# A change to a kernel

A Trainium2 kernel in raw Bass. Each change is traced through the code before it is run; then its result is given, and at the end why.

## The inputs

From the reference program:

~~~python
kernel_name = 'mk_audio_tower_d1_tok_aud1d1024_r4_793f22'
~~~

The reference program's inputs, by name, type and shape:

~~~text
x: float32 [16, 4000]
L0_tok_W_h: float32 [512, 32]
L0_tok_b_h: float32 [512]
L0_tok_W_o: float32 [256, 512]
L0_tok_b_o: float32 [256]
L0_tok_W_r: float32 [256, 32]
L0_tok_b_r: float32 [256]
L0_attn_W_dq: float32 [256, 64]
L0_attn_W_uq: float32 [64, 256]
L0_attn_W_dkv: float32 [256, 64]
L0_attn_W_uk: float32 [64, 256]
L0_attn_W_uv: float32 [64, 256]
L0_attn_W_o: float32 [256, 256]
L0_ffn_router_w: float32 [256, 8]
L0_ffn_router_b: float32 [8]
L0_ffn_w1: float32 [8, 256, 1024]
L0_ffn_b1: float32 [8, 1024]
L0_ffn_w2: float32 [8, 1024, 256]
L0_ffn_b2: float32 [8, 256]
~~~

## The kernel

This version passes the check below. Parts that the changes do not touch are left out, as marked.

~~~python
from contextlib import ExitStack
import concourse.bass as bass
from concourse import mybir
F32 = mybir.dt.float32
F32R = mybir.dt.float32r
BF16 = mybir.dt.bfloat16
I32 = mybir.dt.int32
U32 = mybir.dt.uint32
ALU = mybir.AluOpType
ACT = mybir.ActivationFunctionType
AX = mybir.AxisListType
B, L = 16, 4000
PATCH = 16
S = L // PATCH
TT = S // 2
NT = B * S // TT
NTOK = B * S
D = 256
DC = D // 128
I = 512
# ... lines 21 to 24 left out
E, F, TOPK = 8, 1024, 2
# ... lines 26 to 30 left out
KX = XT_TERMS + 3
ROWS = 256
# ... lines 33 to 37 left out
def build(nc, x, W_h, b_h, tW_o, b_o, W_r, b_r, W_dq, W_uq, W_dkv, W_uk, W_uv, aW_o,
          router_w, router_b, w1, b1, w2, b2, out):
    with ExitStack() as ctx:
# ... lines 41 to 46 left out
        ps = ctx.enter_context(nc.psum_tensor("ps", [128, 8, 512], F32))
# ... lines 48 to 52 left out
        count = sb("count", [128, E], F32)
# ... lines 54 to 58 left out
def tokenizer(env, ctx):
    nc, ps, ident, identb = env["nc"], env["ps"], env["ident"], env["identb"]
# ... lines 61 to 64 left out
    with ExitStack() as own:
# ... lines 66 to 101 left out
        with nc.Block() as block:
# ... lines 103 to 135 left out
            def _(dve):
                dve.memset(xst[:, :, XT_TERMS:KX], 1.0)
                dve.wait_ge(w_in, 80)
                dve.tensor_reduce(bsum[:, :], win[:, :, PATCH:2 * PATCH], AX.X, ALU.add)
                dve.drain()
                dve.tensor_tensor(bsum[:, :], bsum[:, :], bin_[:, :], ALU.add)
                dve.drain()
                dve.tensor_tensor(bsum[:, IC:NJ], bsum[:, IC:NJ], bout[:, :], ALU.add)
# ... lines 144 to 160 left out
            def _(pe):
                pe.wait_ge(ident_ready, 2)
                pe.wait_ge(won_in, 16)
                for k in range(2):
                    for q in range(4):
                        c, n = 2 * k + q // 2, q % 2
                        mm = pe.transpose(ps[:, 5 + k, q * 128:(q + 1) * 128],
                                          won[:, n, c * 128:(c + 1) * 128], ident[:, :])
                    mm.then_inc(won_ps, 1)
                pe.wait_ge(wst_ready, 1)
                for c in range(NJ):
                    mm = pe.transpose(ps[0:KX, 4, :].bitcast(BF16)[:, c * 128:(c + 1) * 128],
                                      wst[:, c, :], identb[:, :])
                mm.then_inc(wt_ps, 1)
                pe.wait_ge(xst_ready, 1)
                for t in range(NT):
                    mm = pe.transpose(ps[0:KX, t // 8, :].bitcast(BF16)[:, (t % 8) * 128:(t % 8) * 128 + TT],
                                      xst[:, t, :], identb[0:TT, 0:TT])
                    if t % 8 == 7:
                        mm.then_inc(xt_ps, 1)
# ... lines 181 to 185 left out
        with nc.Block() as block:
            @block.sync
            def _(sp):
# ... lines 189 to 195 left out
                def pair(e, first, last):
                    for u in range(2):
                        if not last:
# ... lines 199 to 242 left out
                pair(0, True)
                with dve.Fori(1, E) as e:
                    pair(e, False)
            @block.tensor
            def _(pe):
                def pair(e, first):
                    for u in range(2):
                        for c in range(IC):
                            mm = pe.matmul(ps[:, 2 * u + c // 2, (c % 2) * S:(c % 2 + 1) * S],
                                           wt[:, c * 128:(c + 1) * 128],
                                           xt[:, bass.ds((2 * e + u) * S, S)], start=True, stop=True)
                        mm.then_inc(hid_ps, 1)
                    for u in range(2):
                        if not first:
                            pe.wait_ge(h_ready, 2 * e + u - 1)
                        for t in range(2):
                            o = ps[0:TT, 4 + u, t * D:(t + 1) * D]
                            pe.matmul(o, xt[:, bass.ds((2 * e + u) * S + t * TT, TT)],
                                      wt[:, IC * 128:NJ * 128], start=True, stop=False)
                            if t == 0:
                                pe.wait_ge(hid_ready, 2 * e + u + 1)
                            for c in range(IC):
                                mm = pe.matmul(o, hid[u][:, c, t * TT:(t + 1) * TT], wot[:, c, :],
                                               start=False, stop=c == IC - 1)
                        mm.then_inc(h_ps, 1)
                        pe.nop().then_inc(hid_used, 1)
                pair(0, True)
                with pe.Fori(1, E) as e:
                    pair(e, False)
def attention(env):
    nc, ps, ident, identb, sem = env["nc"], env["ps"], env["ident"], env["identb"], env["sem"]
    W_dq, W_uq, W_dkv, W_uk, W_uv, aW_o = (env[k] for k in ("W_dq", "W_uq", "W_dkv", "W_uk", "W_uv", "aW_o"))
    router_w, router_b, acc, rows = (env[k] for k in ("router_w", "router_b", "acc", "rows"))
    count, region0 = env["count"], env["region0"]
    HALF = TT + 1
# ... lines 278 to 283 stand in the diff
            return own.enter_context(nc.sbuf_tensor(name, shape, dt))
        wd = sb("wd", [128, DC, 2, 2, LOW], F32)
        wuh = [sb(f"wuh{k}", [128, H // 2, 2, 4, DK], F32R) for k in range(2)]
        wul = [sb(f"wul{k}", [128, H // 2, 2, 4, DK], F32R) for k in range(2)]
        wvh, wvl = sb("wvh", [128, D], F32R), sb("wvl", [128, D], F32R)
        wo = sb("wo", [128, DC, D], F32)
        rw = sb("rw", [128, DC, E], F32)
        rb = sb("rb", [TT, 1, E], F32)
        ccol = sb("ccol", [128, 4], F32)
        s_q, s_k, s_c, k_one = (ccol[:, j:j + 1] for j in range(4))
        mask_q = sb("mask_q", [TT, 2, HALF], BF16)
        mask_k = sb("mask_k", [TT, 2, HALF], BF16)
        below = sb("below", [TT, TT], BF16)
        ones = sb("ones", [TT, 128], BF16)
        iota_i = sb("iota_i", [TT, E], I32)
        iota_e = sb("iota_e", [TT, 1, E], F32)
        tok_i = sb("tok_i", [TT, 2], I32)
        token = sb("token", [TT, 2], F32)
        reg_i = sb("reg_i", [128, E], I32)
        minus_half = sb("minus_half", [TT, 2], F32)
        h_ln = sb("h_ln", [TT, 2, D], F32)
        h_new = sb("h_new", [TT, 2, D], F32)
        st6 = sb("st6", [TT, 2, 2, 6], F32)
        mv = sb("mv", [TT, 2, 2, 2], F32)
        var_e = sb("var_e", [TT, 2, 2], F32)
        rstd = sb("rstd", [TT, 2, 2], F32)
        less_mean = sb("less_mean", [TT, 2, 2], F32)
        shift = sb("shift", [TT, 2, 2], F32)
        xn = sb("xn", [TT, 2, D], F32)
        xnt = sb("xnt", [128, DC, S], F32)
        cs = sb("cs", [128, 2, S], F32R)
        q_r, k_r = sb("q_r", [128, 2, S], F32R), sb("k_r", [128, 2, S], F32R)
        c_r = q_r
        qs = sb("qs", [128, NG, 2, S], F32R)
        ks = sb("ks", [128, NG, 2, S], F32R)
# ... lines 319 to 321 left out
        p_all = sb("p", [128, 2, 4, BS], F32)
# ... lines 323 to 328 left out
        on = xn
        ont = xnt
        x2t = sb("x2t", [128, DC, S], F32)
        pay = sb("pay", [TT, 2, PW], F32)
        lg = sb("lg", [TT, 2, E], F32)
# ... lines 334 to 341 left out
        rank = sb("rank", [TT, 2, E], F32)
# ... lines 343 to 347 left out
        with nc.Block() as block:
            @block.sync
            def _(sp):
# ... lines 351 to 359 left out
                sp.dma_start(rb[:, 0, :], router_b.rearrange("(o e) -> o e", o=1).broadcast_to([TT, E])).then_inc(rb_in, 16)
# ... lines 361 to 366 left out
            def _(pool):
# ... lines 368 to 388 left out
                pool.tensor_copy(count[:, :], reg_i[:, :])
# ... lines 390 to 423 left out
        s_ps, max_read, max_rows, max_ps, q_aug = (
            sem("s_ps"), sem("max_read"), sem("max_rows"), sem("max_ps"), sem("q_aug"))
        st_ps, exp_done, pv_ps, o_read = sem("st_ps"), sem("exp_done"), sem("pv_ps"), sem("o_read")
        v_ps, v_ready, c_ps, c_round, c_split = sem("v_ps"), sem("v_ready"), sem("c_ps"), sem("c_round"), sem("c_split")
        turn_o_ps, o_normed, turn_n_ps, on_turned, ao_ps, h_done = (
            sem("turn_o_ps"), sem("o_normed"), sem("turn_n_ps"), sem("on_turned"), sem("ao_ps"), sem("h_done"))
# ... lines 430 to 432 left out
        ln2_var, ln2_ready, x2_ready, x2_ps, x2_turned = (
            sem("ln2_var"), sem("ln2_ready"), sem("x2_ready"), sem("x2_ps"), sem("x2_turned"))
        lg_ps, lg_ready, lg_exp, hot_ready, rank_ps, slots_ready = (
            sem("lg_ps"), sem("lg_ready"), sem("lg_exp"), sem("hot_ready"), sem("rank_ps"), sem("slots_ready"))
        rank_read = sem("rank_read")
# ... lines 438 to 440 left out
        with nc.Block() as block:
            @block.sync
            def _(sp):
# ... lines 444 to 450 left out
                def keep(b):
                    sp.wait_ge(h_done, b + 1)
# ... lines 453 to 459 left out
                def ahead(b):
                    sp.wait_ge(xn_ready, b + 2)
                    load_ln(b + 2)
                ahead(1)
                keep(0)
                with sp.Fori(2, LAST) as b:
                    ahead(b)
                    load_res(b - 1, False)
                    keep(b - 1)
                for b in (LAST - 1, LAST):
                    load_res(b, False)
                    keep(b)
                sp.wait_ge(h_kept, 16 * B)
            @block.scalar
            def _(act):
                def exps(n, g, q):
                    act.wait_ge(st_ps, 2 * n + q + 1)
                    act.activation(p[:, g % 2, 2 * q:2 * q + 2, :], ps[0:TT, BST:BST + 2, 0:BS],
# ... lines 478 to 485 left out
                def round_c(b):
                    act.wait_ge(c_ps, b + 1)
                    act.activation(c_r[:, :, :].rearrange("p a n -> p (a n)"), ps[:, BM, 0:2 * S],
                                   ACT.Copy).then_inc(c_round, 1)
                def copy_v(b, first):
# ... lines 491 to 493 left out
                    act.copy(v[:, :, :, 0:DK], ps[0:TT, BM, :].rearrange("p (t h d) -> p t h d", t=2, d=DK)
                             ).then_inc(v_ready, 1)
# ... lines 496 to 498 left out
                def copy_turned(ready, b, dst, done):
                    act.wait_ge(ready, b + 1)
                    act.copy(dst[:, :, :].rearrange("p c n -> p (c n)"), ps[:, BM, 0:2 * S]).then_inc(done, 1)
                def exp_logits(b):
                    act.wait_ge(lg_ready, b + 1)
# ... lines 504 to 529 left out
                def body(b, before, last):
                    back1, back2 = before > 0, before > 1
                    for d in range(NG):
                        n = NG * b + d
                        if d == 2:
                            if back1:
                                act.wait_ge(turn_o_ps, 2 * b)
                            copy_o(n - 2, 0)
                        if back1 or d >= 2:
                            act.wait_ge(pv_ps, n - 1)
                        if d == 0 and back2:
                            ln2(b - 2, before == 2)
                        exps(n, d, 0)
                        if not (last and d > 0):
# ... lines 544 to 546 left out
                        if d == 3 and not last:
                            if back1:
                                ln1(b + 2, turn_n_ps, b)
                            else:
                                ln1(2)
                        if d == 0 and back2:
                            copy_turned(x2_ps, b - 2, x2t, x2_turned)
                        if d == 1 and back2:
                            exp_logits(b - 2)
                        if d == 2 and back1:
                            copy_turned(turn_n_ps, b - 1, ont, on_turned)
                        if d == 0 and back1 or d > 1:
                            copy_o(n - 1, (d - 1) % NG)
                        if d == 0:
                            copy_v(b, not back1)
                        if d == 0 and not last:
                            round_c(b + 1)
                        exps(n, d, 1)
                        if d == 3 and not last:
# ... lines 566 to 568 left out
                with act.Fori(3, LAST) as b:
                    body(b, 3, False)
                body(LAST, 3, True)
                ln2(LAST - 1)
                copy_turned(x2_ps, LAST - 1, x2t, x2_turned)
                copy_o(NG * B - 1, NG - 1)
                exp_logits(LAST - 1)
                copy_turned(turn_n_ps, LAST, ont, on_turned)
                ln2(LAST)
                copy_turned(x2_ps, LAST, x2t, x2_turned)
                exp_logits(LAST)
            @block.gpsimd
            def _(pool):
# ... lines 582 to 597 left out
                with pool.Fori(1, LAST - 1) as placed:
# ... lines 599 to 601 left out
                for b in (LAST - 1, LAST):
                    factors(b, 1, ln2_var, ln2_ready)
                    scatter(b)
                scatter(B)
                pool.wait_ge(scattered, 64 * B)
            @block.vector
            def _(dve):
                def split(out, r, factor, src, done):
                    dve.scalar_tensor_tensor(out=out, in0=r, scalar=factor, in1=src,
                                             op0=ALU.mult, op1=ALU.add).then_inc(done, 1)
# ... lines 612 to 618 left out
                def split_c(b):
                    dve.wait_ge(c_round, b + 1)
                    split(cs[:, :, :].rearrange("p a n -> p (a n)"), c_r[:, :, :].rearrange("p a n -> p (a n)"),
                          s_c, ps[:, BM, 0:2 * S], c_split)
                def maxima(m, q, first=False):
                    if q == 0 and not first:
                        dve.wait_ge(max_rows, m)
                    dve.wait_ge(s_ps, 2 * m + q + 1)
                    dve.tensor_reduce(mx[:, 0, 2 * q:2 * q + 2], ps[0:TT, BSC:BSC + 2, 0:HALF], AX.X, ALU.max)
                    dve.tensor_reduce(mx[:, 1, 2 * q:2 * q + 2], ps[0:TT, BSC:BSC + 2, HALF:BS], AX.X,
                                      ALU.max).then_inc(max_read, 1)
# ... lines 630 to 634 left out
                    dve.scalar_tensor_tensor(out=mxt[:, :, :, :, MAXROW + 1], in0=m4, scalar=-1.0,
                                             in1=mxt[:, :, :, :, MAXROW], op0=ALU.mult,
                                             op1=ALU.subtract).then_inc(max_rows, 1)
                def augment(n, g):
                    dve.wait_ge(max_ps, n + 1)
                    o = qs[:, g, :, :].rearrange("p a n -> p (a n)")
                    dve.tensor_tensor(o, ps[:, BQ, 0:2 * S], o, ALU.add).then_inc(q_aug, 1)
                def norm_o(b, t):
                    dve.wait_ge(turn_o_ps, 2 * b + t + 1)
                    o = ps[0:TT, BM, :].rearrange("p (h c) -> p h c", c=32)
                    dve.reciprocal(rden[:, t, :], o[:, :, DK])
                    dve.drain()
                    dve.tensor_tensor(on[:, t, :].rearrange("p (h c) -> p h c", c=DK), o[:, :, 0:DK],
                                      rden[:, t, :].unsqueeze(2).broadcast_to([TT, H, DK]),
                                      ALU.mult).then_inc(o_normed, 1)
                def stats(h, k, done):
                    for t in range(2):
                        dve.bn_stats(st6[:, k, t, :], h[:, t, :])
                    dve.drain()
                    for t in range(2):
                        dve.bn_aggr(mv[:, k, t, :], st6[:, k, t, :])
                    dve.drain()
                    dve.tensor_scalar(less_mean[:, k, :], mv[:, k, :, 0], -1.0, None, ALU.mult)
                    dve.tensor_scalar(var_e[:, k, :], mv[:, k, :, 1], EPS, None, ALU.add).then_inc(done, 1)
                def ln1_stats(b):
                    dve.wait_ge(ln_loaded, 16 * b + 16)
                    stats(h_ln, 0, ln1_var)
                def add_res(b, first):
                    dve.wait_ge(ao_ps, b + 1)
                    dve.wait_ge(res_loaded, 16 * b + 16)
                    if not first:
                        dve.wait_ge(h_kept, 16 * b)
                    dve.tensor_tensor(h_new[:, :, :].rearrange("p t d -> p (t d)"), ps[0:TT, BM, :],
                                      h_new[:, :, :].rearrange("p t d -> p (t d)"), ALU.add).then_inc(h_done, 1)
                    dve.drain()
# ... lines 670 to 676 stand in the diff
                        dve.max(top[:, t, :], lg[:, t, :])
                    dve.drain()
                    dve.tensor_tensor(lgx[:, :, :], lg[:, :, :], top[:, :, 0:1].broadcast_to([TT, 2, E]),
                                      ALU.subtract).then_inc(lg_ready, 1)
                def choose(b):
                    for t in range(2):
                        dve.max_index(topi[:, t, :], top[:, t, :], lg[:, t, :])
                    dve.drain()
                    dve.tensor_copy(topf[:, :, :], topi[:, :, 0:2])
                    dve.drain()
                    for k in range(2):
                        dve.tensor_tensor(hot[:, k, :, :], iota_e[:, :, :].broadcast_to([TT, 2, E]),
                                          topf[:, :, k:k + 1].broadcast_to([TT, 2, E]), ALU.is_equal)
                    dve.drain()
                    dve.tensor_tensor(hotb[:, :, :], hot[:, 0, :, :], hot[:, 1, :, :], ALU.add).then_inc(hot_ready, 1)
                def gates(b):
                    dve.wait_ge(lg_exp, b + 1)
                    dve.tensor_reduce(small[:, 0, :], ex[:, :, :], AX.X, ALU.add)
                    dve.drain()
                    dve.reciprocal(small[:, 1, :], small[:, 0, :])
                    dve.drain()
                    dve.tensor_tensor(ex[:, :, :], ex[:, :, :],
                                      small[:, 1, :].unsqueeze(2).broadcast_to([TT, 2, E]), ALU.mult)
                    dve.drain()
                    dve.tensor_tensor(pay[:, :, D:D + E], ex[:, :, :], hotb[:, :, :], ALU.mult)
# ... lines 702 to 714 stand in the diff
                    for k in range(2):
                        dve.tensor_reduce(slotf[:, :, k:k + 1], hot[:, k, :, :], AX.X, ALU.add)
                    dve.drain()
                    dve.tensor_copy(slot[:, :, :], slotf[:, :, :]).then_inc(slots_ready, 1)
                for b in range(2):
                    if b:
                        dve.wait_ge(xn_ready, b)
                    ln1_stats(b)
                    if b == 0:
                        split_c(0)
                for m in range(3):
                    split_qk(m, m)
                    if m < 2:
                        for q in range(2):
                            maxima(m, q, m == 0)
                        rows_of_max(m)
                    if m == 0:
                        augment(0, 0)
                def body(b, before, last):
                    back1, back2 = before > 0, before > 1
                    for d in range(NG):
                        n = NG * b + d
                        more = not (last and d > 1)
                        if d == 2 and back1:
# ... lines 739 to 756 stand in the diff
                            augment(n + 1, (d + 1) % NG)
                        if more:
# ... lines 759 to 768 stand in the diff
                    body(b, b, False)
# ... lines 770 to 785 stand in the diff
                def project(m, g):
                    for k, bank, done in ((0, BQ, q_ps), (1, BK, k_ps)):
                        for r in range(2):
                            o = ps[:, bank, r * S:(r + 1) * S]
                            w = 2 * g + r
                            pe.matmul(o, wuh[k][:, w, :, :, :].rearrange("p a r d -> p (a r d)"), cs[:, k, :],
                                      start=True, stop=False)
                            mm = pe.matmul(o, wul[k][:, w, :, :, :].rearrange("p a r d -> p (a r d)"), cs[:, k, :],
                                           start=False, stop=True)
                        mm.then_inc(done, 1)
                def masked(bank, mask, parts):
                    both = ps[0:TT, bank, 0:2 * S].rearrange("p (k n) -> p k n", k=2)[:, :, 0:HALF]
                    pe.matmul(both, identb[0:TT, 0:TT], mask[:, :, :], start=True, stop=False,
                              skip_group_check=True)
                    for lhs, rhs, o in parts:
                        mm = pe.matmul(o, lhs, rhs, start=False, stop=True, skip_group_check=True)
                    return mm
                def scores(m, g, q):
                    for a in range(2):
                        rr = slice(a * LOW, (a + 1) * LOW)
                        mm = masked(BSC + a, mask_q, [
                            (qs[rr, g, q, 0:TT], ks[rr, g, q, 0:HALF], ps[0:TT, BSC + a, 0:HALF]),
                            (qs[rr, g, q, TT:S], ks[rr, g, q, :], ps[0:TT, BSC + a, HALF:BS])])
                    mm.then_inc(s_ps, 1)
                def scores_t(n, g, q):
                    for a in range(2):
                        rr = slice(a * LOW, (a + 1) * LOW)
                        mm = masked(BST + a, mask_k, [
                            (ks[rr, g, q, 0:TT], qs[rr, g, q, :], ps[0:TT, BST + a, 0:S]),
                            (ks[rr, g, q, TT:S], qs[rr, g, q, S - HALF:S], ps[0:TT, BST + a, S:BS])])
                    mm.then_inc(st_ps, 1)
                def values(n, g):
                    for j in range(4):
                        h = 4 * g + j
                        o = ps[32 * j:32 * j + DK + 1, BO_, 0:S]
                        pe.matmul(o, v[:, 0, h, :], p[:, g % 2, j, 0:S], start=True, stop=False,
                                  skip_group_check=True)
                        mm = pe.matmul(o[:, S - HALF:S], v[:, 1, h, :], p[:, g % 2, j, S:BS], start=False, stop=True,
                                       skip_group_check=True)
                    mm.then_inc(pv_ps, 1)
                def turn_max(n, g):
                    for r in range(2):
                        for t in range(2):
                            mm = pe.transpose(ps[:, BQ, r * S + t * TT:r * S + (t + 1) * TT],
                                              mxt[:, t, r, :, :].rearrange("p a c -> p (a c)"), ident[0:TT, 0:TT])
                    mm.then_inc(max_ps, 1)
                def values_of(b):
                    for t in range(2):
                        o = ps[0:TT, BM, t * D:(t + 1) * D]
                        c = cs[:, 1, t * TT:(t + 1) * TT]
                        pe.matmul(o, c, wvh[:, :], start=True, stop=False)
                        mm = pe.matmul(o, c, wvl[:, :], start=False, stop=True)
                    mm.then_inc(v_ps, 1)
                def compress(b):
                    for k in range(2):
                        for c in range(DC):
                            mm = pe.matmul(ps[:, BM, k * S:(k + 1) * S],
                                           wd[:, c, k, :, :].rearrange("p r l -> p (r l)"), xnt[:, c, :],
                                           start=c == 0, stop=c == DC - 1)
                    mm.then_inc(c_ps, 1)
                def turn(src, done):
                    for c in range(DC):
                        for t in range(2):
                            mm = pe.transpose(ps[:, BM, c * S + t * TT:c * S + (t + 1) * TT],
                                              src[:, t, c * 128:(c + 1) * 128], ident[0:TT, 0:TT])
                    mm.then_inc(done, 1)
                def turn_o(t):
                    for g in range(NG):
                        mm = pe.transpose(ps[0:TT, BM, g * 128:(g + 1) * 128],
                                          os_[:, g, t * TT:(t + 1) * TT], ident[:, :])
                    mm.then_inc(turn_o_ps, 1)
                def out_proj():
                    for t in range(2):
                        for c in range(DC):
                            mm = pe.matmul(ps[0:TT, BM, t * D:(t + 1) * D], ont[:, c, t * TT:(t + 1) * TT],
                                           wo[:, c, :], start=c == 0, stop=c == DC - 1)
                    mm.then_inc(ao_ps, 1)
# ... lines 863 to 873 stand in the diff
                    pe.matmul(o[2], ones[:, :], hotb[:, 0, :], start=True, stop=False)
                    pe.matmul(o[2], ones[:, :], hotb[:, 1, :], start=False, stop=True).then_inc(rank_ps, 1)
                pe.wait_ge(xn_ready, 1)
                turn(xn, xt_ps)
                pe.wait_ge(xn_turned, 1)
                compress(0)
                pe.wait_ge(xn_ready, 2)
                pe.wait_ge(c_split, 1)
                turn(xn, xt_ps)
                for m in range(3):
                    if m:
                        pe.wait_ge(q_split, m)
                        pe.wait_ge(k_split, m)
                    project(m, m)
                    if m < 2:
                        pe.wait_ge(q_split, m + 1)
                        pe.wait_ge(k_split, m + 1)
                        for q in range(2):
                            if m or q:
                                pe.wait_ge(max_read, 2 * m + q)
                            scores(m, m, q)
                    if m == 0:
                        pe.wait_ge(max_rows, 1)
                        turn_max(0, 0)
                        pe.wait_ge(max_ps, 1)
                        pe.wait_ge(q_aug, 1)
                def body(b, before, last):
                    back1, back2 = before > 0, before > 1
                    for d in range(NG):
                        n = NG * b + d
                        proj, ahead, turned = not (last and d > 0), not (last and d > 1), not (last and d == 3)
# ... lines 905 to 917 stand in the diff
                        scores_t(n, d, 0)
                        if proj:
                            pe.wait_ge(c_split, b + 1 if d == 0 else b + 2)
                            pe.wait_ge(k_split, n + 3)
                            project(n + 3, (d + 3) % NG)
                        if d == 0:
                            pe.wait_ge(xn_turned, b + 2)
                        if d == 0 and back2:
                            pe.wait_ge(x2_ready, b - 1)
# ... lines 927 to 943 stand in the diff
                            turn(on, turn_n_ps)
                        if d == 0:
                            if back2:
                                pe.wait_ge(x2_turned, b - 1)
                            values_of(b)
                        if back1 or d > 0:
                            if d == 1:
                                pe.wait_ge(v_ready, b + 1)
                            if back1 or d > 1:
                                pe.wait_ge(o_read, n - 1)
                            values(n - 1, (d - 1) % NG)
                        if turned:
                            pe.wait_ge(max_rows, n + 2)
                            if proj:
                                pe.wait_ge(q_split, n + 4)
                            turn_max(n + 1, (d + 1) % NG)
                        if d == 0 and not last:
                            pe.wait_ge(v_ready, b + 1)
                            compress(b + 1)
                        if d == 2 and back1:
                            pe.wait_ge(on_turned, b)
                            out_proj()
                        pe.wait_ge(exp_done, 2 * n + 1)
                        scores_t(n, d, 1)
                        if d == 1 and back1:
# ... lines 969 to 977 stand in the diff
                            pe.wait_ge(xn_ready, b + 3)
                            turn(xn, xt_ps)
                for b in range(3):
                    body(b, b, False)
                with pe.Fori(3, LAST) as b:
# ... lines 983 to 1013 stand in the diff
    nc, ps, ident, sem = env["nc"], env["ps"], env["ident"], env["sem"]
    acc, rows, out, b2 = (env[k] for k in ("acc", "rows", "out", "b2"))
    w1s, w2s, b1s, count, region0 = (env[k] for k in ("w1s", "w2s", "b1s", "count", "region0"))
    SPARE = E * REGION
    STEPS = NTOK // ROWS + 1
    with ExitStack() as own:
        def sb(name, shape, dt):
            return own.enter_context(nc.sbuf_tensor(name, shape, dt))
        step_i = sb("step_i", [1, STEPS], I32)
        step = sb("step", [1, 1, STEPS], F32)
        tile_i = sb("tile_i", [1, W16], I32)
        tile = sb("tile", [1, W16, 1], F32)
        exp_i = sb("exp_i", [1, E], I32)
        expert = sb("expert", [1, 1, E], F32)
        over = sb("over", [1, E, STEPS], F32)
        used = sb("used", [1, E], F32)
        need = sb("need", [1, E], F32)
        ends = [sb(f"ends{k}", [1, E], F32) for k in range(2)]
        begin = sb("begin", [1, E], F32)
        base = sb("base", [1, E], F32)
        mine = sb("mine", [1, W16, E], F32)
        work = sb("work", [1, W16, E], F32)
        row_f = sb("row_f", [1, W16], F32)
        any_f = sb("any_f", [1, W16], F32)
        exp_f = sb("exp_f", [1, W16], F32)
        table = sb("table", [1, 2, W16], I32)
        part_i = sb("part_i", [128, RP], I32)
        part = sb("part", [128, RP], F32)
        padding = sb("padding", [128, RP, PW], F32)
        starts = sb("starts", [1, E], I32)
        b2_all = sb("b2_all", [128, E, D], F32)
        target = sb("target", [128, RP], I32)
        zero = sb("zero", [128, RP], I32)
        base_ready, pads_ready, padded, spare_out, b2_in = (
            sem("base_ready"), sem("pads_ready"), sem("padded"), sem("spare_out"), sem("b2_in"))
        with nc.Block() as block:
            @block.sync
            def _(sp):
                sp.dma_start(b2_all[:, :, :], b2.rearrange("(o e) d -> o e d", o=1).broadcast_to([128, E, D])
# ... lines 1053 to 1074 left out
            def _(dve):
# ... lines 1076 to 1084 left out
                dve.tensor_scalar(padding[:, :, D + E], part[:, :], float(NTOK), None, ALU.add)
                dve.tensor_copy(starts[:, :], count[0:1, :])
                dve.drain()
                dve.nop().then_inc(pads_ready, 1)
                tt(used[:, :], count[0:1, :], region0[0:1, :], ALU.subtract)
                tt(over[:, :, :], used[:, :].unsqueeze(2).broadcast_to([1, E, STEPS]),
                   step[:, :, :].broadcast_to([1, E, STEPS]), ALU.is_gt)
                dve.tensor_reduce(need[:, :], over[:, :, :], AX.X, ALU.add)
                dve.drain()
                src = need
                for k, shift in enumerate((1, 2, 4)):
                    dst = ends[k % 2]
                    dve.tensor_copy(dst[:, 0:shift], src[:, 0:shift])
                    tt(dst[:, shift:E], src[:, shift:E], src[:, 0:E - shift], ALU.add)
                    src = dst
                last = src
                tt(begin[:, :], last[:, :], need[:, :], ALU.subtract)
                dve.scalar_tensor_tensor(out=base[:, :], in0=begin[:, :], scalar=-float(ROWS), in1=region0[0:1, :],
                                         op0=ALU.mult, op1=ALU.add)
                dve.drain()
                wide = [1, W16, E]
                tt(mine[:, :, :], tile[:, :, :].broadcast_to(wide), begin[:, :].unsqueeze(1).broadcast_to(wide), ALU.is_ge)
                tt(work[:, :, :], tile[:, :, :].broadcast_to(wide), last[:, :].unsqueeze(1).broadcast_to(wide), ALU.is_lt)
                tt(mine[:, :, :], mine[:, :, :], work[:, :, :], ALU.mult)
                tt(work[:, :, :], mine[:, :, :], expert[:, :, :].broadcast_to(wide), ALU.mult)
                dve.tensor_reduce(exp_f[:, :], work[:, :, :], AX.X, ALU.add)
                dve.tensor_reduce(any_f[:, :], mine[:, :, :], AX.X, ALU.add)
                dve.drain()
                tt(work[:, :, :], mine[:, :, :], base[:, :].unsqueeze(1).broadcast_to(wide), ALU.mult)
                dve.tensor_reduce(row_f[:, :], work[:, :, :], AX.X, ALU.add)
# ... lines 1115 to 1118 left out
                tt(row_f[:, :], row_f[:, :], tile[:, :, 0], ALU.add)
                dve.scalar_tensor_tensor(out=row_f[:, :], in0=any_f[:, :], scalar=-float(SPARE), in1=row_f[:, :],
                                         op0=ALU.mult, op1=ALU.add)
                dve.drain()
                dve.tensor_scalar(row_f[:, :], row_f[:, :], float(SPARE), None, ALU.add)
# ... lines 1124 to 1140 left out
        BT, BH, BY = 0, 1, 5
# ... lines 1142 to 1148 left out
        with nc.Block() as block:
# ... lines 1150 to 1172 left out
            def _(act):
# ... lines 1174 to 1188 left out
                def step(i, u, first=False, ahead=2):
                    if ahead:
# ... lines 1191 to 1193 left out
                    if ahead > 1:
# ... lines 1195 to 1200 left out
                for i in range(2 * LOOPED, NTILE):
                    step(i, i % 2, ahead=min(2, NTILE - 1 - i))
            @block.vector
            def _(dve):
# ... lines 1205 to 1221 left out
                def result(i, u, first):
# ... lines 1223 to 1227 left out
                    dve.tensor_tensor(yt[u][:, :, :], ps[:, BY + u, :].rearrange("p (t d) -> p t d", d=D),
                                      b2_all[:, bass.ds(e, 1), :].broadcast_to([128, RP, D]), ALU.add)
# ... lines 1230 to 1238 left out
                def step(i, u, first=False, ahead=2):
                    if ahead:
# ... lines 1241 to 1243 left out
                    if ahead > 1:
                        low_x(i + 2, u)
                    result(i, u, first)
                    if ahead > 1:
# ... lines 1248 to 1254 left out
                for i in range(2 * LOOPED, NTILE):
                    step(i, i % 2, ahead=min(2, NTILE - 1 - i))
            @block.gpsimd
            def _(pool):
                def add(i, u, first):
# ... lines 1260 to 1262 left out
                    pool.tensor_tensor(target[:, :], toki[u][:, :], zero[:, :], ALU.add)
                    pool.drain()
                    for t in range(RP):
                        pool.indirect_dma_start(
                            out=acc[:, :], out_offset=bass.IndirectOffsetOnAxis(ap=target[:, t:t + 1], axis=0),
                            in_=yt[u][:, t, :], in_offset=None, compute_op=ALU.add).then_inc(y_added, 16)
                add(0, 0, True)
                add(1, 1, False)
                with pool.Fori(1, NTILE // 2) as k:
                    for u in range(2):
                        add(2 * k + u, u, False)
                if NTILE % 2:
                    add(NTILE - 1, 0, False)
            @block.tensor
            def _(pe):
                def expert_of(i):
                    return pe.value_load(table[0:1, 1, bass.ds(i, 1)], min_val=0, max_val=E - 1)
                def turn(i, u):
                    pe.wait_ge(rows_in[u], 8 * i + 16 - 8 * u)
                    for c in range(DC):
                        for t in range(RP):
                            mm = pe.transpose(ps[:, BT, c * ROWS + t * 128:c * ROWS + (t + 1) * 128],
                                              pay[u][:, t, c * 128:(c + 1) * 128], ident[:, :])
                    mm.then_inc(xt_ps, 1)
                def up(i, u, e, first=False):
                    pe.wait_ge(x_split, i + 1)
                    for j in range(FC):
# ... lines 1290 to 1292 left out
                        for c in range(DC):
                            for wp, xp in ((0, 0), (0, 1), (1, 0)):
                                w = w1s[:, bass.ds(e, 1), c, wp, j * 128:(j + 1) * 128].rearrange("p o f -> p (o f)")
                                mm = pe.matmul(hidden(j), w, xs[u][:, c, xp, :], start=n == 0, stop=n == 3 * DC - 1)
                                n += 1
                        if j % HC == HC - 1:
                            mm.then_inc(h_ps, 1)
                def down(i, u, e, first):
                    if not first:
                        pe.wait_ge(y_ready, i - 1)
                    for t in range(RP):
                        for j in range(FC):
                            if t == 0 and j % HC == 0:
                                pe.wait_ge(h_split, 2 * i + j // HC + 1)
                            for hp, wp in ((0, 0), (0, 1), (1, 0)):
                                w = w2s[:, bass.ds(e, 1), j, wp, :].rearrange("p o d -> p (o d)")
                                mm = pe.matmul(ps[:, BY + u, t * D:(t + 1) * D], hs[u][:, j, hp, t * 128:(t + 1) * 128],
                                               w, start=j == 0 and hp == 0 and wp == 0, stop=j == FC - 1 and hp == 1)
                    mm.then_inc(y_ps, 1)
                def step(i, u, e, e_next, first=False, ahead=2):
                    if ahead:
                        up(i + 1, 1 - u, e_next)
                    if ahead > 1:
                        turn(i + 2, u)
                    down(i, u, e, first)
                turn(0, 0)
                e0, e1, e2 = (expert_of(i) for i in range(3))
                up(0, 0, e0, True)
                turn(1, 1)
# ... lines 1322 to 1329 left out
                for n, i in enumerate(left):
                    step(i, i % 2, of[n], of[n + 1], ahead=min(2, NTILE - 1 - i))
# ... lines 1332 to 1334 left out
def kernel(**inputs):
# ... lines 1336 to 1344 left out
    args.append(nc.dram_tensor("out_0", (B, S, D), F32, kind="ExternalOutput").ap())
# ... lines 1346 to 1348 left out
~~~

## The check

Each version is built for the chip and then run in the instruction-level simulator with its race detector on. The run must end, and the outputs must be finite and agree with the reference within bounds. A version can fail by a data race, a semaphore race, a deadlock, NaN or inf, wrong values, a read of memory that it has not written, or a refusal by the build. The simulator fills memory that was never written with NaN and refuses most reads of bytes that still belong to an earlier tile.

## Change 1, to the kernel above

~~~diff
--- before.py
+++ after.py
@@ -278,6 +278,7 @@
     BS = HALF + S
     MAXROW = 3 * DK
     BQ, BK, BSC, BST, BO_, BM = 0, 1, 2, 4, 6, 7
+    BR = BS + 2 * E
     LAST = B - 1
     with ExitStack() as own:
         def sb(name, shape, dt):
@@ -670,7 +671,7 @@
                     stats(h_new, 1, ln2_var)
                 def logits(b):
                     dve.wait_ge(lg_ps, b + 1)
-                    dve.tensor_tensor(lg[:, :, :], ps[0:TT, BM, 0:2 * E].rearrange("p (t e) -> p t e", e=E),
+                    dve.tensor_tensor(lg[:, :, :], ps[0:TT, BSC, BS:BS + 2 * E].rearrange("p (t e) -> p t e", e=E),
                                       rb[:, :, :].broadcast_to([TT, 2, E]), ALU.add)
                     dve.drain()
                     for t in range(2):
@@ -702,13 +703,15 @@
                     dve.tensor_copy(pay[:, :, D + E], token[:, :])
                     dve.drain()
                     dve.tensor_scalar(token[:, :], token[:, :], float(S), None, ALU.add)
+                def take_ranks(b):
+                    dve.wait_ge(rank_ps, b + 1)
+                    dve.tensor_tensor(rank[:, :, :],
+                                      ps[0:TT, BSC, BR:BR + 2 * E].rearrange("p (t e) -> p t e", e=E),
+                                      count[0:TT, :].unsqueeze(1).broadcast_to([TT, 2, E]), ALU.add)
+                    dve.drain()
+                    dve.tensor_tensor(count[:, :], count[:, :], ps[:, BSC, BR + 2 * E:BR + 3 * E],
+                                      ALU.add).then_inc(rank_read, 1)
                 def place(b):
-                    dve.wait_ge(rank_ps, b + 1)
-                    r = ps[0:TT, BM, 0:3 * E].rearrange("p (t e) -> p t e", e=E)
-                    dve.tensor_tensor(rank[:, :, :], r[:, 0:2, :],
-                                      count[0:TT, :].unsqueeze(1).broadcast_to([TT, 2, E]), ALU.add)
-                    dve.drain()
-                    dve.tensor_tensor(count[:, :], count[:, :], ps[:, BM, 2 * E:3 * E], ALU.add).then_inc(rank_read, 1)
                     for k in range(2):
                         dve.tensor_tensor(hot[:, k, :, :], hot[:, k, :, :], rank[:, :, :], ALU.mult)
                     dve.drain()
@@ -739,18 +742,23 @@
                             norm_o(b - 1, 1)
                         if d == 3 and back1:
                             add_res(b - 1, not back2)
+                        if d == 1 and back2:
+                            dve.wait_ge(s_ps, 2 * n + 5)
+                            logits(b - 2)
                         if more:
                             maxima(n + 2, 0)
-                        if d == 1 and back2:
-                            logits(b - 2)
                         if not (last and d > 0):
                             if back1 or d > 0:
                                 dve.wait_ge(st_ps, 2 * n)
                             split_qk(n + 3, (d + 3) % NG)
-                        if d == 3 and back2:
-                            place(b - 2)
                         if d == 1 and back1:
                             norm_o(b - 1, 0)
+                        if d == 1 and back2:
+                            choose(b - 2)
+                        if d == 2 and back2:
+                            if more:
+                                dve.wait_ge(s_ps, 2 * n + 6)
+                            take_ranks(b - 2)
                         if more:
                             maxima(n + 2, 1)
                         if not (last and d == 3):
@@ -759,10 +767,9 @@
                             rows_of_max(n + 2)
                         if d == 0 and not last:
                             split_c(b + 1)
-                        if d == 1 and back2:
-                            choose(b - 2)
                         if d == 2 and back2:
                             gates(b - 2)
+                            place(b - 2)
                         if d == 1 and not last:
                             ln1_stats(b + 2)
                 for b in range(3):
@@ -770,16 +777,18 @@
                 with dve.Fori(3, LAST) as b:
                     body(b, 3, False)
                 body(LAST, 3, True)
+                norm_o(LAST, 0)
                 logits(LAST - 1)
-                norm_o(LAST, 0)
                 norm_o(LAST, 1)
                 choose(LAST - 1)
                 gates(LAST - 1)
+                take_ranks(LAST - 1)
                 place(LAST - 1)
                 add_res(LAST, False)
                 logits(LAST)
                 choose(LAST)
                 gates(LAST)
+                take_ranks(LAST)
                 place(LAST)
             @block.tensor
             def _(pe):
@@ -863,11 +872,11 @@
                 def route_logits():
                     for t in range(2):
                         for c in range(DC):
-                            mm = pe.matmul(ps[0:TT, BM, t * E:(t + 1) * E], x2t[:, c, t * TT:(t + 1) * TT],
+                            mm = pe.matmul(ps[0:TT, BSC, BS + t * E:BS + (t + 1) * E], x2t[:, c, t * TT:(t + 1) * TT],
                                            rw[:, c, :], start=c == 0, stop=c == DC - 1)
                     mm.then_inc(lg_ps, 1)
                 def ranks():
-                    o = [ps[0:TT if k < 2 else 128, BM, k * E:(k + 1) * E] for k in range(3)]
+                    o = [ps[0:TT if k < 2 else 128, BSC, BR + k * E:BR + (k + 1) * E] for k in range(3)]
                     pe.matmul(o[0], below[:, :], hotb[:, 0, :], start=True, stop=True)
                     pe.matmul(o[1], below[:, :], hotb[:, 1, :], start=True, stop=False)
                     pe.matmul(o[1], ones[:, 0:TT], hotb[:, 0, :], start=False, stop=True)
@@ -905,13 +914,10 @@
                         if ahead:
                             pe.wait_ge(k_split, n + 3)
                             pe.wait_ge(max_read, 2 * n + 4)
+                            if d == 1 and back2:
+                                pe.wait_ge(x2_turned, b - 1)
+                                route_logits()
                             scores(n + 2, (d + 2) % NG, 0)
-                        if d == 1 and back2:
-                            if last:
-                                pe.wait_ge(v_ready, B)
-                            else:
-                                pe.wait_ge(c_split, b + 2)
-                            route_logits()
                         pe.wait_ge(q_aug, n + 1)
                         if back1 or d > 0:
                             pe.wait_ge(exp_done, 2 * n)
@@ -927,17 +933,17 @@
                             turn(pay, x2_ps)
                         if d == 1 and back1:
                             pe.wait_ge(o_read, NG * b)
-                            if back2:
-                                pe.wait_ge(lg_ready, b - 1)
+                            if last:
+                                pe.wait_ge(v_ready, B)
                             else:
                                 pe.wait_ge(c_split, b + 2)
                             turn_o(0)
-                        if d == 3 and back2:
-                            pe.wait_ge(h_done, b)
+                        if ahead:
+                            pe.wait_ge(max_read, 2 * n + 5)
+                        if d == 2 and back2:
                             pe.wait_ge(hot_ready, b - 1)
                             ranks()
                         if ahead:
-                            pe.wait_ge(max_read, 2 * n + 5)
                             scores(n + 2, (d + 2) % NG, 1)
                         if d == 2 and back1:
                             pe.wait_ge(o_normed, 2 * b)
@@ -969,9 +975,7 @@
                             pe.wait_ge(o_normed, 2 * b - 1)
                             turn_o(1)
                         if d == 3 and not last:
-                            if back2:
-                                pe.wait_ge(rank_read, b - 1)
-                            elif back1:
+                            if back1:
                                 pe.wait_ge(h_done, b)
                             else:
                                 pe.wait_ge(c_split, b + 2)
@@ -983,31 +987,30 @@
                     body(b, 3, False)
                 body(LAST, 3, True)
                 pe.wait_ge(x2_ready, LAST)
-                pe.wait_ge(rank_read, LAST - 1)
+                pe.wait_ge(h_done, LAST)
                 turn(pay, x2_ps)
                 pe.wait_ge(exp_done, 2 * NG * B)
                 pe.wait_ge(o_read, NG * B - 1)
                 values(NG * B - 1, NG - 1)
                 pe.wait_ge(o_read, NG * B)
                 pe.wait_ge(x2_turned, LAST)
+                turn_o(0)
+                pe.wait_ge(rank_read, LAST - 1)
                 route_logits()
-                pe.wait_ge(lg_ready, LAST)
-                turn_o(0)
                 pe.wait_ge(o_normed, 2 * B - 1)
                 turn_o(1)
                 pe.wait_ge(o_normed, 2 * B)
+                turn(on, turn_n_ps)
                 pe.wait_ge(hot_ready, LAST)
                 ranks()
-                pe.wait_ge(rank_read, LAST)
-                turn(on, turn_n_ps)
                 pe.wait_ge(on_turned, B)
                 out_proj()
                 pe.wait_ge(x2_ready, B)
                 pe.wait_ge(h_done, B)
                 turn(pay, x2_ps)
                 pe.wait_ge(x2_turned, B)
+                pe.wait_ge(rank_read, LAST)
                 route_logits()
-                pe.wait_ge(lg_ready, B)
                 pe.wait_ge(hot_ready, B)
                 ranks()
 def experts(env):
~~~

### Trace

1. Hunks in order.
- `BR = BS + 2 * E`: BS = 126+250 = 376, so BR = 392.
- `logits` reads bank 2 (BSC), columns 376:392, instead of bank 7 (BM).
- `take_ranks` is split from `place`. It reads bank 2 columns 392:416 and increments `rank_read`.
- Vector body: `logits` moves before `maxima(n+2, 0)` behind `s_ps`. `choose` moves up at d=1, `take_ranks` goes to d=2 behind `s_ps`, and `place` goes to d=2 after `gates`.
- Vector tail is reordered.
- `route_logits` and `ranks` write bank 2.
- PE body: both move next to `scores`. Waits on `c_split`/`v_ready`, `lg_ready`, `h_done` and `rank_read` are moved or removed.
- PE tail is reordered.

2. Do the new columns overlap the scores? `masked` writes k*250+0..125, so 0..125 and 250..375. The parts write up to BS = 376 exclusive. Logits take 376..391 and ranks 392..415, below 512. There is no overlap, and 416*4 bytes stays inside the 2 KiB bank.

3. Do written bits hurt? The PSUM page says a starting matmul clears the bits, not the data, over the whole bank and the quadrants it writes. `route_logits` finishes both groups before `scores` starts, and `ranks` finishes o[1] before o[2] starts. The identity matmul in `masked` clears the bits again, so columns 126..249 still overwrite. No group is open across another's start, and the logit and rank data survive.

4. Does `route_logits` collide with a reader of bank 2? At d=1, b=3, n=13, PE waits `max_read` 2n+4 = 30. `maxima(14,1)` raises it to 2*14+2 = 30. The next bank 2 reader on the Vector queue is `logits(1)`, behind `dve.wait_ge(s_ps, 2 * n + 5)` = 31. That is `scores(15,0)`, whose count is 2*15+1 = 31, issued after `route_logits`. Matmuls complete in program order, so both writes have ended. At b=LAST=15, d=1, `ahead` is still true, so the call exists.

5. Who holds PE off bank 2 during `logits` and `maxima(n+2,0)`? PE next writes the bank in `scores(n+2,1)`, behind `pe.wait_ge(max_read, 2 * n + 5)`. The increment follows `logits` on the strict-FIFO Vector queue. `lg_ps` counts 1 at b=2, and `logits(0)` asks for 1. Closed.

6. Ranks at d=2, b=3, n=14: PE waits `max_read` 33, from `maxima(16,0)`, then `hot_ready` 2 from `choose(1)` at d=1. It writes ranks, then `scores(16,1)`, making `s_ps` 34. Vector waits for 2n+6 = 34 and `rank_ps` 2, then reads. The next PE write is `scores(17,0)`, waiting `max_read` 34, incremented by `maxima(16,1)` after `take_ranks`. Ordered both ways.

7. Last trip, d=2, n=62: `ahead` is false, so neither `max_read` wait is issued. Could `ranks` write while `maxima(63,1)` still reads? `hot_ready` 14 does not help, since `choose` precedes that maxima on the queue. But PE has already passed `pe.wait_ge(q_aug, n + 1)` = 63, raised by `augment(62)`, which runs at d=1 after `maxima(63,1)`. The Vector FIFO puts the read earlier. That line closes the gap. `take_ranks` needs no `s_ps` here: `rank_ps` 14 is the last bank 2 write until the tail.

8. Bank 7 after the removed waits. At d=0 it serves `turn(pay)`, `values_of` and `compress(b+1)`. `turn_o(0)` waits `c_split` b+2, the count of `split_c(b+1)`. On the last trip there is no compress, and `v_ready` B covers the value copy. `turn_o(1)` waits `o_normed` 2b-1, `turn(on)` waits 2b, and `out_proj` waits `on_turned` b. At d=3 `turn(xn)` waits `h_done` b, raised by `add_res(b-1)`, the reader of `out_proj`. Ranks and logits no longer use the bank, so `rank_read` and `lg_ready` are not owed.

9. Deadlock at d=1: Vector needs `s_ps` 2n+5 and `lg_ps`, both issued before any PE wait on Vector's work at d=1. PE then waits `c_split`, `o_read` (raised at d=0) and issues `turn_o(0)`, then waits `max_read` 2n+5. Vector runs `maxima`, `split_qk`, `norm_o` (its turn is issued before `scores(n+2,1)`), `choose`, then `maxima(n+2,1)`. No cycle. ScalarE's `exp_logits` waits on `lg_ready`, given before PE needs `exp_done` 2n+1.

10. Deadlock at d=2: `norm_o(b-1,1)` needs `turn_o(1)`, issued at the end of PE d=1. `hot_ready` came at d=1, so `ranks` issues. Vector's `s_ps` 2n+6 follows from it, with `max_read` 2n+5 already raised by `maxima(n+2,0)`. `gates` needs `lg_exp` b-1 from ScalarE's d=1. No cycle.

11. Buffers. `x2t` is written before `x2_turned` b-1, waited before `route_logits`; its next overwrite needs `x2_ps` from a later PE turn. `hotb` is rewritten by the next `choose`, after `take_ranks` waited on `rank_ps`. `rank` is drained in `take_ranks` before `place` reads it. `hot` is untouched by `gates`. `slot` is written earlier than before; its wait against the previous scatter lies in omitted lines, but `gates` writes `pay`, the source of that same scatter, at the same d=2.

12. Operands: each Vector instruction takes one PSUM input, fp32. Columns 408:416 are written on 128 partitions by `ones[:, :]`, matching `count[:, :]`; columns 392:408 are read on 0:TT only. Every byte read is written.

13. Tail, PE: `h_done` 15 frees bank 7, then `turn(pay)`. `x2_turned` 15 precedes `turn_o(0)`. `rank_read` 14 comes from `take_ranks(13)` in the last body, then `route_logits` makes `lg_ps` 15. Vector: `norm_o(15,0)`, `logits(14)` asking 15, `norm_o(15,1)` and `choose(14)`. PE `turn_o(1)` waits `o_normed` 31, `turn(on)` 32, `ranks` waits `hot_ready` 15, which follows the logits read. `gates(14)` needs `lg_exp` 15, given once ScalarE copies the last o, already waited by PE.

14. Tail continued: `take_ranks(14)` asks `rank_ps` 15, the fifteenth call. `place(14)` precedes `add_res(15)`, so the scatter is free before `ln2(15)`. The final `route_logits` waits `rank_read` 15; `ranks` waits `hot_ready` 16, after `logits(15)`. The counts end at 16 everywhere.

15. Weighing: no fault was found. The riskiest access is the last trip's `ranks()` into bank 2 without a `max_read` wait; `pe.wait_ge(q_aug, n + 1)` together with the Vector queue order closes it. What remains is a group check on the bank shared with the `skip_group_check` groups, about which the Trainium skill does not say. The forecast is a pass.

Verdict before the run: it passes the check (chance of passing: 86 in 100).

### Result

The version passed the check.

## Why change 1 passed

A near version failed with a data race:

~~~text
PsumBankConflict: PSUM bank conflict (core 0): DVE READ(ps) and the earlier PE WRITE(ps) both use PSUM bank 2, partitions 0-31, and nothing orders them: the earlier instruction is PE instruction #779 and engine DVE is only synchronized with PE instructions through #778.
Prior Instruction I-2631 :  PE Matmult out=[dt.float32@ps_set+1024:[[4096, 125], [250, 2], [1, 126]]] in=[dt.bfloat16@mask_q_set:[[252, 125], [1, 252]], dt.bfloat16@identb_set:[[128, 125], [1, 125]]] start_tensor_calc=True stop_tensor_calc=False tile_size=(128, 128) tile_position=(0, 0) 
[cut]
~~~

From that version to this one:

~~~diff
--- before.py
+++ after.py
@@ -744,4 +744,5 @@
                             add_res(b - 1, not back2)
                         if d == 1 and back2:
+                            dve.wait_ge(s_ps, 2 * n + 5)
                             logits(b - 2)
                         if more:
@@ -756,4 +757,6 @@
                             choose(b - 2)
                         if d == 2 and back2:
+                            if more:
+                                dve.wait_ge(s_ps, 2 * n + 6)
                             take_ranks(b - 2)
                         if more:
~~~

The weakest place is Vector reading routing results in bank 2 while PE goes straight on to `scores` in that bank. Disjoint columns (376:416 against 0:376) do not help: the PSUM page forbids two engines in one bank and quadrant at once.

`lg_ps` and `rank_ps` prove only that the routing matmuls ended. The near version had just those waits, and its message names a PE write to bank 2 from `mask_q` and `identb`, shape `[250, 2], [1, 126]`: the first matmul of `masked` in `scores`, #779, with Vector synchronized through #778. The message does not name the read; likely it is `logits(0)` at b=2, d=1, n=9.

Here `dve.wait_ge(s_ps, 2 * n + 5)` (23) waits for `scores(11, 0)`. At d=2, `2 * n + 6` does the same for `scores(n+2, 1)` before `take_ranks`. The next `scores` waits for a `max_read` incremented by a maxima queued behind the read. On the last trip's d=2 no scores follow, so `if more` may skip the wait. The old kernel kept these results in bank 7, where `lg_ready`, `rank_read` and related waits held PE back.

On a chip. No chip run of this version is shown, and a pass in the simulator leaves that open.

The trace in hindsight. The forecast was right. Steps 4 and 6 decided it: both `s_ps` waits were matched to the scores written after the routing matmuls (31 at n=13, 34 at n=14), and both recount correctly. Step 5 closed the other direction with `max_read` 2n+5. Step 7 recounts too: `q_aug` 63 comes from `augment(62)`, queued after `maxima(63, 1)`. 

Step 11 left the wait on `slot` before the previous scatter to omitted lines. The pass settles that doubt and step 15's about a group check, for this check only. Step 15 ranked the last trip's `ranks()` as riskiest, whereas the near version broke on the Vector read beside `scores`.

To carry over. When results move into spare columns of a PSUM bank that PE keeps writing, check that the reader waits for PE's last write to that bank before the read, not just for the matmul that made the data, and that PE's next write there waits for the read.
